# A change to a kernel

A Trainium2 kernel in raw Bass. Each change is traced through the code before it is run; then its result is given, and at the end why.

## The inputs

The reference program's inputs, by name, type and shape:

~~~text
x: float32 [6250, 512]
src: int32 [100000]
dst: int32 [100000]
L0_gnn_t_emb: float32 [256]
L0_gnn_W: float32 [512, 512]
L0_gnn_b: float32 [512]
L0_gnn_Wt: float32 [256, 512]
L0_gnn_bt: float32 [512]
L1_gnn_Wl1: float32 [512, 512]
L1_gnn_Wr1: float32 [512, 512]
L1_gnn_b1: float32 [512]
L1_gnn_Wl2: float32 [512, 512]
L1_gnn_Wr2: float32 [512, 512]
L1_gnn_b2: float32 [512]
~~~

## The kernel

This version passes the check below. Parts that the changes do not touch are left out, as marked.

~~~python
import concourse.bass as bass
from concourse import mybir
from contextlib import ExitStack
def gnn_resnorm(nc, x, src, dst, t_emb, w0, b0, wt, bt, wl1t, wr1t, b1, wl2t, wr2t, b2, out):
    fp32, bf16 = mybir.dt.float32, mybir.dt.bfloat16
    i32, i16 = mybir.dt.int32, mybir.dt.int16
    ALU, ACT = mybir.AluOpType, mybir.ActivationFunctionType
    N, D = x.shape
    E = src.shape[0]
    P = 128
    T = -(-N // P)
    TAIL = N - (T - 1) * P
    KD = D // P
# ... lines 14 to 16 left out
    WT = 2 * T
    WIN_BITS = 127
    assert WT + 1 <= WIN_BITS
    CH = 2
    GROUP = CH * P
    SLOTS = 8
    HR = 4
    FRONT = SLOTS * GROUP
    REAL = -(-(FRONT + E) // GROUP)
    NBLK = -(-REAL // SLOTS)
    NG = NBLK * SLOTS
    assert NBLK % 2 == 0
    STEP = 2 * FRONT
    NC = NG * CH
    QC = 8
    CQ = NC // QC
# ... lines 33 to 35 left out
    PR = 2
    HID = 2
    LAG = 3
# ... lines 39 to 45 stand in the diff
    CB = 4
    TX = T + 1
    WX = 2 * TX
    PAD = 20000
    MOST = FRONT + CAP * EC
# ... lines 51 to 57 stand in the diff
    assert DW * (-(-CCOLS // CB) + 1) <= BATCH_BITS
    XL = 2 + -(-(T - 2) // 8)
# ... lines 60 to 65 stand in the diff
    assert len(TWOS) == 7 * PAIRS
    HB = 34
    EPAD = NG * GROUP
    NB, BT = 7, T // 7
# ... lines 70 to 72 left out
    with ctx:
        def sb(name, shape, dt, scope=ctx):
            return scope.enter_context(nc.sbuf_tensor(name, shape, dt))
# ... lines 76 to 81 left out
        table0 = nc.dram_tensor("table0", [T * P, D], fp32, kind="Internal").ap()
        rows32 = [nc.dram_tensor(f"rows32_{n}", [T * P, D], fp32, kind="Internal").ap() for n in range(1, NL)]
        tables = [table0] + rows32
        X = sb("X", [P, T, D], fp32)
        idx_tab = sb("idx_tab", [P, (NBLK + 2) * SLOTS * CH], i16)
        dst_tab = sb("dst_tab", [P, NC], i16)
# ... lines 88 to 95 left out
        ones = sb("ones", [P, P], fp32)
# ... lines 97 to 99 left out
        zeros = sb("zeros", [P, P], bf16)
        dinv = sb("dinv", [P, T], fp32)
# ... lines 102 to 106 left out
        unsorted = sb("unsorted", [1, 8], i32)
        start_blk = sb("start_blk", [1, 1], i32)
        counts = sb("counts", [P, CTILES, P], i16)
        cbuf = sb("cbuf", [P, P], fp32)
# ... lines 111 to 116 stand in the diff
        dst_next = sb("dst_next", [P, EC], i32, early)
# ... lines 118 to 131 left out
        dst_f = sb("dst_f", [P, NC], fp32, mid)
        ended_f = sb("ended_f", [P, SB * P], fp32, mid)
        assert 4 * NC <= 4 * SLOTS * CH * H
        stage = sb("stage", [P, 2, BT, D], fp32, mid)
# ... lines 136 to 138 left out
        end_w = sb("end_w", [P, WX], fp32, mid)
# ... lines 140 to 156 left out
        dense_f = sb("dense_f", [1, 6, DW + 1], fp32, mid)
        dense_i = sb("dense_i", [1, 4, DW + 1], i32, mid)
# ... lines 159 to 165 stand in the diff
        sort = ExitStack()
# ... lines 167 to 172 left out
        before = sb("before", [P, P], fp32, sort)
# ... lines 174 to 187 left out
        src_f = sb("src_f", [P, QC, P], fp32, loads)
# ... lines 189 to 203 stand in the diff
        sum_ps = pb("sum_ps", [P, D], fp32)
        aggT_ps = pb("aggT_ps", [P, D], fp32)
        selfT_ps = pb("selfT_ps", [P, D], fp32)
        prod_ps = pb("prod_ps", [P, PR * D], fp32)
        root_ps = pb("root_ps", [P, D], fp32)
        iota_ps = pb("iota_ps", [P, D], fp32)
        dense_ps = pb("dense_ps", [P, D], fp32)
        hist_ps = root_ps
        dense_rng_ps = dense_ps
# ... lines 213 to 219 stand in the diff
            out_stored start_made ranges_ps ranges_made c_made c_used c_ready c_taken cbuf_ready dense_done last_sum ended_ps ended_copied base_ps rel_made b_loaded end_copied b2_added slot_claimed x_tail_zero""".split()
        names += """order_read order_ps order_known sort_loaded sort_consts sort_oh_made sort_ranked sort_placed
            sort_counted sort_scattered sort_taken sort_read sort_made sort_done""".split()
        S = {n: sem(n) for n in names}
# ... lines 224 to 227 left out
        def tile_of_x(t1):
            return X2[:, bass.ds(t1 * D - D, D)]
        def free_again(n, L, uses):
            return L * (n == SLOTS - 1) + 1 + uses
# ... lines 232 to 238 stand in the diff
        def each_block(eng, b0, L, part, step=1):
            begin = (NBLK - b0) * L
# ... lines 241 to 252 stand in the diff
            return prod_ps[:, bass.ds(((t1 + T * L) % PR) * D, D)]
# ... lines 254 to 263 left out
        def rooted_before(which, b):
            return nc.values_load_multi_w_load_instructions(
                rooted[0:1, bass.ds(b * (SLOTS // HR), SLOTS // HR + 1)], engines=[which], min_val=0, max_val=T + 1,
                skip_runtime_bounds_check_because="held between 0 and T + 1 when it is made")[1]
        def tile_at(w1, lag):
            return nc.s_assert_within(((w1 + 1) >> 1) - (lag + 1) // 2, 1, T, skip_runtime_bounds_check_because="the first windows are left out")
        def batches(eng, first, end, part):
            with eng.If(end > first):
                with eng.Fori(first & BATCH_BITS, end) as g:
                    part(g)
                eng.nop()
        def each(eng, first, end, part, most=WT):
            with eng.If(end > first):
                with eng.Fori(first & WIN_BITS, end) as w:
                    part(nc.s_assert_within(w + 1, 1, most, skip_runtime_bounds_check_because="a window or tile of the graph"))
                eng.nop()
# ... lines 280 to 289 left out
        def _(sp):
# ... lines 291 to 326 left out
            for k in range(KE):
                for row in range(2):
                    sp.dma_start(tcol[:, k, row:row + 1],
# ... lines 330 to 336 stand in the diff
            load_bias(b1)
            stored = (S["stage_stored0"], S["stage_stored1"])
# ... lines 339 to 345 stand in the diff
            sp.wait_ge(S["tabs_made"], 2)
            sp.wait_ge(S["b0_made"], 1)
# ... lines 348 to 358 stand in the diff
                t1 = nc.s_assert_within(t + 1, 1, T, skip_runtime_bounds_check_because="a tile of the graph")
                sp.wait_ge(S["h_ready"], t1)
                sp.wait_ge(S["h_stored"], t1 * 16 + 16 * (HID + LAG - 1))
                sp.dma_start(rows32[1][rows_of(t1), :], hidden(t1)).then_inc(S["h_stored"], 16)
# ... lines 363 to 374 left out
        def _(pool):
# ... lines 376 to 392 left out
            nc.gpsimd.iota(iota_row[:, :], [[1, P]], base=0, channel_multiplier=0,
                           allow_small_or_imprecise_dtypes=True).then_inc(S["consts_made"], 1)
            pool.wait_ge(S["consts_made"], 1)
            nc.gpsimd.affine_select(out=lifted[:, :], in_=lifted[:, :], compare_op=ALU.is_ge, fill=0.0, base=-CAP,
                                    pattern=[[0, 1]], channel_multiplier=1)
# ... lines 398 to 403 stand in the diff
                                    pattern=[[NODE, DW + 1]], channel_multiplier=-1)
            nc.gpsimd.iota(iota_s[:, :], [[P, SB]], base=0, channel_multiplier=1,
                           allow_small_or_imprecise_dtypes=True).then_inc(S["consts_made"], 1)
            pool.wait_ge(S["order_known"], 1)
            with pool.If(pool.value_load(unsorted[0:1, 0:1], min_val=0, max_val=EPAD) > 0):
# ... lines 409 to 414 left out
                with pool.Fori(0, EC) as c:
                    pool.wait_ge(S["sort_placed"], c + 1)
                    for k, rows in enumerate((src_rows, dst_rows)):
                        pool.sem_inc(S["sort_taken"], 1)
                        nc.gpsimd.indirect_dma_start(
                            out=rows.rearrange("g (e a) -> (g e) a", a=1),
                            out_offset=bass.IndirectOffsetOnAxis(ap=place_i[:, 0:1], axis=0),
                            in_=edge_val[:, k:k + 1], in_offset=None,
# ... lines 423 to 440 stand in the diff
                    pool.wait_ge(S["stage_stored1"], 16 * 3 * PAIRS)
# ... lines 442 to 461 left out
        def _(dve):
            v = nc.vector
            count = [0]
            def link(ins):
                count[0] += 1
                ins.then_inc(S["chain"], 1)
                dve.wait_ge(S["chain"], count[0])
# ... lines 469 to 502 left out
            v.tensor_scalar(dinv[:, :], deg[:, :], 1.0, None, ALU.add).then_inc(S["deg_made"], 1)
# ... lines 504 to 581 left out
            link(v.tensor_scalar(pick[:, SB + 1, 0:T], end_g[:, :].rearrange("p (t h) -> p t h", h=2)[:, :, 1],
# ... lines 583 to 611 stand in the diff
                v.tensor_copy(bin_row[0:1, :], selfT_ps[0:1, :]).then_inc(S["b0_made"], 1)
            def tile_end_counts():
                dve.wait_ge(S["ended_ps"], 1)
                v.tensor_copy(ended[0:1, 1:1 + NG], hist_ps[0:1, 0:NG])
                v.tensor_copy(rooted[0:1, 1:2 + NW], aggT_ps[0:1, 0:1 + NW])
                v.tensor_copy(halves[0:1, 1:2 + NW], aggT_ps[0:1, P:P + 1 + NW])
                v.tensor_copy(ended_f[0:1, :], hist_ps[0:1, 0:SB * P]).then_inc(S["ended_copied"], 1)
            def column_numbers():
                dve.wait_ge(S["tabs_made"], 2)
                link(v.tensor_copy(iota_ps[:, 0:H], iota_row[:, 0:H]))
            def relative_targets():
# ... lines 623 to 629 left out
# ... lines 630 to 650 stand in the diff
                dve.wait_ge(S["c_used"], g + 1)
                v.tensor_tensor(oh_src[:, bass.ds((g & 1) * P, P), :], iota_row[:, :].unsqueeze(2).to_broadcast([P, P, CB]),
# ... lines 653 to 665 stand in the diff
                    dve.wait_ge(S["root_ready"], r + (T + 1) * (L - 1))
                    if L == 1:
                        v.tensor_tensor(tile_of_x(prev), root_ps[:, :], b_all[:, :],
                                        ALU.add).then_inc(S["root_added"], 1)
                    else:
                        v.tensor_tensor(tile_of_x(prev), b_all[:, :], tile_of_x(prev),
                                        ALU.add).then_inc(S["b2_added"], 1)
                        dve.wait_ge(S["b2_added"], prev)
                        v.tensor_tensor(tile_of_x(prev), root_ps[:, :], tile_of_x(prev),
                                        ALU.add).then_inc(S["root_added"], 1)
                dve.nop()
# ... lines 677 to 697 left out
                    v.tensor_tensor(agg[0:H, :], sum_ps[0:H, :], half_sum[:, :], ALU.add).then_inc(S["agg_ready"], 1)
# ... lines 699 to 703 left out
                    v.tensor_tensor(agg[:, :], dense_ps[:, :], agg[:, :], ALU.add).then_inc(S["agg_ready"], 1)
                with dve.Else():
                    dve.wait_ge(S["half_taken"], w1 + WT * L)
                    v.tensor_tensor(agg[H:P, :], sum_ps[0:H, :], half_sum[:, :], ALU.add).then_inc(S["agg_ready"], 1)
# ... lines 708 to 721 left out
            for L in range(NL):
# ... lines 723 to 752 left out
                def groups(i, b):
                    ends = halves_before(mybir.EngineType.DVE, b)
                    if L > 0:
                        rounds = rooted_before(mybir.EngineType.DVE, b)
# ... lines 757 to 762 stand in the diff
                if L == 0:
                    half_block(0, bass.ds(b0 * (SLOTS * CH), HR * CH), slot_read[HR - 1], free_again(HR - 1, L, 0))
# ... lines 765 to 770 stand in the diff
# ... lines 771 to 784 left out
        def _(act):
# ... lines 786 to 791 stand in the diff
            act.wait_ge(S["consts_made"], 1)
            a.activation(sqsum[:, 0:1], eps[:, 0:1], ACT.Sqrt)
            act.wait_ge(S["deg_made"], 1)
            a.activation(dinv[:, :], dinv[:, :], ACT.Sqrt).then_inc(S["deg_made"], 1)
            act.wait_ge(S["deg_made"], 3)
            act.wait_ge(S["x_loaded"], 16 * XL)
            def edge_tables():
                act.wait_ge(S["src_ps"], 1)
                a.activation(idx_tab[:, 0:4 * CQ], tmp_ps[0][:, 0:4 * CQ], ACT.Copy)
                a.activation(idx_tab[:, 4 * CQ:NC], tmp_ps[1][:, 0:NC - 4 * CQ], ACT.Copy).then_inc(S["tabs_made"], 1)
# ... lines 802 to 841 stand in the diff
            def take_transposed(L, t1):
                act.wait_ge(S["aggT_done"], t1 + (T * L + 1))
                a.activation(aggT[:, :], aggT_ps[:, :], ACT.Copy).then_inc(S["aggT_ready"], 1)
# ... lines 845 to 851 stand in the diff
# ... lines 852 to 857 left out
            def own_rows(L, r):
# ... lines 859 to 870 stand in the diff
                act.wait_ge(S["mean_ready"], t1 + (ends + LAG))
                a.activation(junk, tile_of_x(t1), ACT.Square, bias=column(sums, t1),
                             accum_out=column(sqsum, t1)).then_inc(S["squares_made"], 1)
# ... lines 874 to 880 left out
            for L in range(NL):
                if L == 1:
                    act.wait_ge(S["x_stored"], 16 * T)
                elif L == 2:
# ... lines 885 to 910 stand in the diff
                else:
# ... lines 912 to 919 stand in the diff
        def _(pe):
            mm = nc.tensor.matmul
            def clear(bank, cols):
                return mm(bank[:, 0:cols], zeros[:, :], zeros[:, 0:1].to_broadcast([P, cols]), start=True, stop=False,
                          skip_group_check=True)
# ... lines 925 to 936 left out
            def count(b, half):
                pe.wait_ge(S["oh_ready"], b + 1)
                for c in range(HB):
                    last = mm(hist_ps[:, 0:TX], oh_lo[:, half, :, c], oh_hi[:, half, :, c], start=False, stop=False,
                              skip_group_check=True)
                last.then_inc(S["oh_used"], 1)
# ... lines 943 to 981 left out
            mm(selfT_ps[0:2, :], ones[0:2, 0:2], bin_row[0:2, :], start=False, stop=True).then_inc(S["bias_ps"], 1)
            pe.wait_ge(S["b0_made"], 1)
            mm(selfT_ps[:, :], ones[0:1, :], bin_row[0:1, :], start=True, stop=True).then_inc(S["b0_all_ps"], 1)
# ... lines 985 to 1007 stand in the diff
# ... lines 1008 to 1029 left out
            def weigh(L, t1, half):
                if half == 0:
                    pe.wait_ge(S["wl_loaded"], 16 * (L + 1))
# ... lines 1033 to 1039 stand in the diff
            def add_chunk(of, n, j, fresh):
                return mm(sum_ps[j * H:(j + 1) * H, :], of[:, j, :], raw[:, n, j, :], start=fresh, stop=False,
                          skip_group_check=True)
            def after_sums():
# ... lines 1044 to 1050 stand in the diff
                pe.wait_ge(S["root_added"], r + (T * (L - 1) + LAG))
                pe.wait_ge(S["selfT_ready"], r + (T + 2) * (L - 1))
                by_weights(root_ps[:, :], selfT, 1, S["root_ready"])
                pe.wait_ge(S["self_loaded"], (r + (own_loads(L) + L - 1)) * 16)
                pe.wait_ge(S["cbuf_ready"], r + (counts_read(L) + 1))
                add_dense(selfbuf[:, :], False)
# ... lines 1057 to 1068 stand in the diff
                                               ident[:, :])
                last.then_inc(S["selfT_done"], 1)
            clear(sum_ps, D)
# ... lines 1072 to 1079 stand in the diff
                    if L == 1:
# ... lines 1081 to 1084 left out
                    else:
# ... lines 1086 to 1098 stand in the diff
                        pe.wait_ge(S["oh_made"], i * (SLOTS // HR) + (n // HR + 1))
                    pe.wait_ge(slot_full[n], i * (16 * CH) + 16 * CH)
# ... lines 1101 to 1136 left out
~~~

## The check

Each version is built for the chip and then run in the instruction-level simulator with its race detector on. The run must end, and the outputs must be finite and agree with the reference within bounds. A version can fail by a data race, a semaphore race, a deadlock, NaN or inf, wrong values, a read of memory that it has not written, or a refusal by the build. The simulator fills memory that was never written with NaN and refuses most reads of bytes that still belong to an earlier tile.

## Change 1, to the kernel above

~~~diff
--- before.py
+++ after.py
@@ -39,7 +39,7 @@
     FIN_AT, DEV_AT, NORM_AT = 3, 4, 6
     NL = 3
     EC = -(-E // P)
-    CAP = 32
+    CAP = 23
     NODE = 4
     DW = P // NODE
     KEYS = NODE * T
@@ -51,7 +51,6 @@
     B0MAX = 2 * (MOST // STEP)
     CCOLS = -(-MOST // P) + CB
     CTILES = T + 3
-    EARLY_STAGES = 8
     BATCH_BITS = 2 ** 11 - 1
     BLOCK_BITS = 255
     assert NL * NBLK <= BLOCK_BITS
@@ -60,6 +59,10 @@
     SORT_GAP = 3600
     ROUND_HALVES = 62
     assert MOST < 2 ** 15 and ROUND_HALVES + (SLOTS // HR) * B0MAX < NW
+    COUNT_BLOCKS = DW // 2
+    DENSE_BLOCKS = -(-T // 2)
+    OWN0 = 2 * DENSE_BLOCKS
+    assert COUNT_BLOCKS + DENSE_BLOCKS + B0MAX < NBLK and OWN0 + 1 < CTILES
     GMAX = DW * (-(-CCOLS // CB) + 1)
     TWOS = [(t, min(2, T // 7 - t % (T // 7))) for t in range(T) if t % (T // 7) % 2 == 0]
     PAIRS = len(TWOS) // 7
@@ -111,6 +114,7 @@
         lifted = sb("lifted", [P, 1], fp32)
         dense_first = sb("dense_first", [1, DW + 1], i32)
         dense_shift = sb("dense_shift", [1, DW + 1], i32)
+        key_base = sb("key_base", [P, DW], fp32)
         idx_ring = sb("idx_ring", [P, 2 * SLOTS * CH], i32)
         early = ExitStack()
         dst_nat = sb("dst_nat", [P, EC], i32, early)
@@ -159,7 +163,18 @@
         mid.close()
         oh = sb("oh", [P, SLOTS, CH, H], fp32)
         oh_next = sb("oh_next", [P, CH, H], fp32)
-        W = sb("W", [P, 2, KD, D], fp32)
+        W_left = sb("W_left", [P, KD, D], fp32)
+        dense = ExitStack()
+        src_i = sb("src_i", [P, CCOLS], i32, dense)
+        part_i = sb("part_i", [P, CCOLS], i32, dense)
+        hi_f = sb("hi_f", [P, CCOLS], fp32, dense)
+        src_lo = sb("src_lo", [P, CCOLS], bf16, dense)
+        key = sb("key", [P, CCOLS], fp32, dense)
+        oh_key = sb("oh_key", [P, 2 * KEYS, CB], bf16, dense)
+        oh_src = sb("oh_src", [P, 2 * P, CB], bf16, dense)
+        dense.close()
+        W_right = sb("W_right", [P, KD, D], fp32)
+        W = (W_left, W_right)
         agg = sb("agg", [P, D], fp32)
         aggT = sb("aggT", [P, D], fp32)
         half_sum = sb("half_sum", [H, D], fp32)
@@ -189,15 +204,6 @@
         drow_f = sb("drow_f", [P, QC, P], fp32, loads)
         loads.close()
         raw = sb("raw", [P, SLOTS, CH, D], fp32)
-        dense = ExitStack()
-        src_i = sb("src_i", [P, CCOLS], i32, dense)
-        part_i = sb("part_i", [P, CCOLS], i32, dense)
-        hi_f = sb("hi_f", [P, CCOLS], fp32, dense)
-        src_lo = sb("src_lo", [P, CCOLS], bf16, dense)
-        key = sb("key", [P, CCOLS], fp32, dense)
-        oh_key = sb("oh_key", [P, 2 * KEYS, CB], bf16, dense)
-        oh_src = sb("oh_src", [P, 2 * P, CB], bf16, dense)
-        dense.close()
         hbuf = sb("hbuf", [P, HID, D], fp32)
         selfT = sb("selfT", [P, D], fp32)
         selfbuf = sb("selfbuf", [P, D], fp32)
@@ -213,7 +219,7 @@
         tmp_ps = [prod_ps[:, n * D:(n + 1) * D] for n in range(PR)] + [iota_ps, sum_ps[:, 0:D]]
         names = """edges_copied pad_made dst_loaded x_loaded consts_made oh_ready oh_used hist_done deg_made
             total_ps rows_loaded rows_cast src_ps dst_ps tabs_made loads_done bias_ps b0_made b0_all_ps bias_made x_biased ended_made
-            staged_act staged_pool stage_stored0 stage_stored1 wl_loaded wr_loaded chain oh_made
+            staged_act staged_dve stage_stored0 stage_stored1 wl_loaded wr_loaded chain oh_made
             self_loaded sum_ready half_taken agg_ready aggT_done aggT_ready prod_ready prod_read next_made next_used
             own_added selfT_done selfT_ready root_ready root_added root_taken
             mean_ready squares_made rstd_ready norm_ready x_stored h_stored h_ready x_reloaded idx_copied
@@ -232,7 +238,7 @@
         def rows_of(t1):
             return bass.ds((t1 % T) * P, P)
         def counts_read(L):
-            return (0, T, 2 * T + 3)[L]
+            return (0, OWN0, OWN0 + T + 3)[L]
         def first_block(eng):
             eng.wait_ge(S["start_made"], 1)
             return eng.value_load(start_blk[0:1, 0:1], min_val=0, max_val=B0MAX)
@@ -241,12 +247,21 @@
             with eng.Fori(begin & BLOCK_BITS, begin + (NBLK - b0), step) as i:
                 part(i, nc.s_assert_within(i + (b0 - begin), 0, NBLK - 1,
                                            skip_runtime_bounds_check_because="the blocks from the first one on"))
-        def dense_bounds(which, table, q):
+        def dense_bounds(which, table, w):
             return nc.values_load_multi_w_load_instructions(
-                table[0:1, q * 8:q * 8 + 9], engines=[which], min_val=(0 if table is dense_first else -CB * GMAX),
+                table[0:1, bass.ds(w, 2)], engines=[which], min_val=(0 if table is dense_first else -CB * GMAX),
                 max_val=GMAX, skip_runtime_bounds_check_because="counts of batches, bounded by the capped number of edges")[1]
+        def early_blocks(eng, i, count_part, dense_part):
+            with eng.If(i < COUNT_BLOCKS):
+                count_part(nc.s_assert_within(i, 0, COUNT_BLOCKS - 1, skip_runtime_bounds_check_because="asked just here"))
+            with eng.Else():
+                with eng.If(i < COUNT_BLOCKS + DENSE_BLOCKS):
+                    dense_part(nc.s_assert_within((i - COUNT_BLOCKS) & 31, 0, DENSE_BLOCKS - 1,
+                                                  skip_runtime_bounds_check_because="asked just here"))
+                eng.nop()
+            eng.nop()
         def own_loads(L):
-            return (0, 0, T + 2, 2 * T + 5)[L]
+            return (0, OWN0, OWN0 + T + 2, OWN0 + 2 * T + 5)[L]
         def column(per_node, t1):
             return per_node[:, bass.ds(t1 - 1, 1)]
         def product(L, t1):
@@ -330,7 +345,7 @@
                                  t_emb[k * P:(k + 1) * P].rearrange("(p a) -> p a", a=1)).then_inc(S["loads_done"], 16)
             sp.dma_start(late_wt[:, :, :], wt.rearrange("(k p) d -> p k d", p=P)).then_inc(S["loads_done"], 16)
             def load_weights(n, w, done):
-                sp.dma_start(W[:, n, :, :], w.rearrange("(k p) d -> p k d", p=P)).then_inc(S[done], 16)
+                sp.dma_start(W[n][:, :, :], w.rearrange("(k p) d -> p k d", p=P)).then_inc(S[done], 16)
             def load_bias(row):
                 sp.dma_start(b_all[:, :], row.rearrange("(a d) -> a d", a=1).to_broadcast([P, D])
                              ).then_inc(S["b_loaded"], 16)
@@ -339,7 +354,7 @@
             for n, (first, many) in enumerate(TWOS):
                 b, k = first // BT, first % BT
                 sp.wait_ge(S["staged_act"], n + 1)
-                sp.wait_ge(S["staged_pool"], first + many - n - 1)
+                sp.wait_ge(S["staged_dve"], first + many - n - 1)
                 row = (first + 1) % T * P
                 sp.dma_start(table0[row:row + many * P, :].rearrange("(t p) d -> p t d", p=P),
                              stage[:, b % 2, k:k + many, :]).then_inc(stored[b % 2], 16)
@@ -348,11 +363,16 @@
             sp.wait_ge(S["stage_stored0"], 16 * 4 * PAIRS)
             sp.wait_ge(S["stage_stored1"], 16 * 3 * PAIRS)
             load_weights(0, w0, "wl_loaded")
-            load_weights(1, wr1t, "wr_loaded")
-            with sp.Fori(0, T) as t:
+            def store_x(t):
                 t1 = nc.s_assert_within(t + 1, 1, T, skip_runtime_bounds_check_because="a tile of the graph")
                 sp.wait_ge(S["norm_ready"], t1)
                 sp.dma_start(rows32[0][rows_of(t1), :], tile_of_x(t1)).then_inc(S["x_stored"], 16)
+            with sp.Fori(0, T // 2) as t:
+                store_x(t)
+            sp.wait_ge(S["c_taken"], DW + 2)
+            load_weights(1, wr1t, "wr_loaded")
+            with sp.Fori(T // 2, T) as t:
+                store_x(t)
             load_weights(0, wl1t, "wl_loaded")
             sp.wait_ge(S["x_stored"], 16 * T)
             with sp.Fori(0, T) as t:
@@ -398,6 +418,8 @@
             nc.gpsimd.affine_select(out=ident[:, :], in_=ident[:, :], compare_op=ALU.not_equal, fill=1.0, base=0,
                                     pattern=[[-1, P]], channel_multiplier=1).then_inc(S["consts_made"], 1)
             pool.wait_ge(S["hist_done"], 1)
+            nc.gpsimd.iota(key_base[:, :], [[KEYS, DW]], base=-P * T, channel_multiplier=0,
+                           allow_small_or_imprecise_dtypes=True)
             nc.gpsimd.iota(iota_w[:, :], [[1, WX]], base=0, channel_multiplier=0,
                            allow_small_or_imprecise_dtypes=True)
             nc.gpsimd.affine_select(out=node_mask[:, :], in_=ones[:, 0:DW + 1], compare_op=ALU.is_gt, fill=0.0, base=0,
@@ -423,18 +445,10 @@
                             bounds_check=last_edge, oob_is_err=False).then_inc(S["sort_scattered"], 16)
                 pool.wait_ge(S["sort_done"], 2)
             pool.nop()
-            pool.wait_ge(S["deg_made"], 3)
-            pool.wait_ge(S["x_loaded"], 16 * XL)
-            for n, (first, many) in enumerate(TWOS):
-                b = first // BT
-                if b >= 2 and first % BT == 0:
-                    pool.wait_ge((S["stage_stored0"], S["stage_stored1"])[b % 2], 16 * PAIRS * (b // 2))
-                if many == 2:
-                    t = first + 1
-                    nc.gpsimd.tensor_scalar(stage[:, b % 2, t % BT, :], X[:, t, :], dinv[:, t:t + 1], None,
-                                            ALU.mult).then_inc(S["staged_pool"], 1)
             b0 = first_block(pool)
             pool.wait_ge(S["b0_all_ps"], 1)
+            pool.wait_ge(S["ranges_made"], 1)
+            pool.wait_ge(S["tabs_made"], 2)
             for L in range(NL):
                 if L == 0:
                     pool.wait_ge(S["stage_stored0"], 16 * 4 * PAIRS)
@@ -583,29 +597,6 @@
                                  half_last[:, :], 0.0, ALU.is_le, ALU.add, accum_out=ended_t[:, :]))
             link(v.tensor_scalar(rooted_w[:, 0:1], ended_t[:, :], 1.0, rooted_w[:, 1:2], ALU.add, ALU.max))
             v.tensor_tensor(rooted_w[:, 0:1], rooted_w[:, 0:1], rooted_f[:, 1:2], ALU.min).then_inc(S["ended_made"], 1)
-            dve.wait_ge(S["ranges_ps"], 1)
-            whole = dense_f[0:1, 0, :]
-            pos = dense_f[0:1, 1, :]
-            link(v.tensor_scalar(whole[:, 0:1], unsorted[0:1, 0:1], 1.0, None, ALU.min))
-            link(v.tensor_scalar(whole[:, 1:2], whole[:, 0:1], -1.0, 1.0, ALU.mult, ALU.add))
-            link(v.tensor_scalar(pos[:, :], dense_rng_ps[0:1, 0:DW + 1], whole[:, 1:2], None, ALU.mult))
-            v.tensor_scalar(whole[:, 2:3], end_w[0:1, 1:2], whole[:, 0:1], None, ALU.mult)
-            link(v.tensor_scalar(dense_i[:, 0, :], pos[:, :], float(FRONT), None, ALU.add))
-            link(v.tensor_scalar(dense_f[0:1, 2, :], pos[:, :], whole[:, 2:3], float(FRONT + P - 1), ALU.add, ALU.add))
-            v.tensor_copy(dense_i[:, 1, :], dense_f[0:1, 2, :])
-            link(v.tensor_scalar(dense_i[:, 2, :], dense_i[:, 0, :], 7, None, ALU.arith_shift_right))
-            link(v.tensor_scalar(dense_i[:, 3, :], dense_i[:, 1, :], 7, None, ALU.arith_shift_right))
-            link(v.tensor_tensor(dense_i[:, 1, 0:DW], dense_i[:, 3, 1:DW + 1], dense_i[:, 2, 0:DW], ALU.subtract))
-            link(v.tensor_scalar(dense_i[:, 0, 0:DW], dense_i[:, 1, 0:DW], CB - 1, None, ALU.add))
-            link(v.tensor_scalar(dense_i[:, 1, 0:DW], dense_i[:, 0, 0:DW], 2, None, ALU.arith_shift_right))
-            link(v.tensor_copy(dense_f[0:1, 3, 0:DW], dense_i[:, 1, 0:DW]))
-            v.memset(dense_f[0:1, 4, 0:1], 0.0)
-            link(v.tensor_tensor_scan(dense_f[0:1, 4, 1:DW + 1], ones[0:1, 0:DW], dense_f[0:1, 3, 0:DW], 0.0, ALU.mult,
-                                      ALU.add))
-            v.tensor_copy(dense_first[:, :], dense_f[0:1, 4, :])
-            link(v.tensor_copy(dense_f[0:1, 5, :], dense_i[:, 2, :]))
-            v.scalar_tensor_tensor(dense_shift[:, :], dense_f[0:1, 4, :], float(-CB), dense_f[0:1, 5, :], ALU.mult,
-                                   ALU.add).then_inc(S["ranges_made"], 1)
             def biases():
                 dve.wait_ge(S["bias_ps"], 1)
                 dve.wait_ge(S["consts_made"], 2)
@@ -630,21 +621,59 @@
                 v.tensor_scalar(dst_rel[:, 0:NC], dst_f[:, :], -1.0, float(H), ALU.max,
                                 ALU.min).then_inc(S["rel_made"], 1)
                 dve.wait_ge(S["rel_made"], 1)
-            dve.wait_ge(S["tabs_made"], 2)
-            link(v.tensor_copy(src_i[:, :], idx_tab[:, 0:CCOLS]))
-            link(v.tensor_scalar(part_i[:, :], src_i[:, :], 7, None, ALU.arith_shift_right))
-            link(v.tensor_copy(hi_f[:, :], part_i[:, :]))
-            link(v.scalar_tensor_tensor(key[:, :], dst_f[:, 0:CCOLS], float(T), hi_f[:, :], ALU.mult, ALU.add))
-            link(v.tensor_scalar(part_i[:, :], src_i[:, :], P - 1, None, ALU.bitwise_and))
-            link(v.tensor_copy(src_lo[:, :], part_i[:, :]))
-            tile_end_counts()
-            column_numbers()
+            def ranges():
+                dve.wait_ge(S["ranges_ps"], 1)
+                whole = dense_f[0:1, 0, :]
+                pos = dense_f[0:1, 1, :]
+                link(v.tensor_scalar(whole[:, 0:1], unsorted[0:1, 0:1], 1.0, None, ALU.min))
+                link(v.tensor_scalar(whole[:, 1:2], whole[:, 0:1], -1.0, 1.0, ALU.mult, ALU.add))
+                link(v.tensor_scalar(pos[:, :], dense_rng_ps[0:1, 0:DW + 1], whole[:, 1:2], None, ALU.mult))
+                v.tensor_scalar(whole[:, 2:3], end_w[0:1, 1:2], whole[:, 0:1], None, ALU.mult)
+                link(v.tensor_scalar(dense_i[:, 0, :], pos[:, :], float(FRONT), None, ALU.add))
+                link(v.tensor_scalar(dense_f[0:1, 2, :], pos[:, :], whole[:, 2:3], float(FRONT + P - 1), ALU.add, ALU.add))
+                v.tensor_copy(dense_i[:, 1, :], dense_f[0:1, 2, :])
+                link(v.tensor_scalar(dense_i[:, 2, :], dense_i[:, 0, :], 7, None, ALU.arith_shift_right))
+                link(v.tensor_scalar(dense_i[:, 3, :], dense_i[:, 1, :], 7, None, ALU.arith_shift_right))
+                link(v.tensor_tensor(dense_i[:, 1, 0:DW], dense_i[:, 3, 1:DW + 1], dense_i[:, 2, 0:DW], ALU.subtract))
+                link(v.tensor_scalar(dense_i[:, 0, 0:DW], dense_i[:, 1, 0:DW], CB - 1, None, ALU.add))
+                link(v.tensor_scalar(dense_i[:, 1, 0:DW], dense_i[:, 0, 0:DW], 2, None, ALU.arith_shift_right))
+                link(v.tensor_copy(dense_f[0:1, 3, 0:DW], dense_i[:, 1, 0:DW]))
+                v.memset(dense_f[0:1, 4, 0:1], 0.0)
+                link(v.tensor_tensor_scan(dense_f[0:1, 4, 1:DW + 1], ones[0:1, 0:DW], dense_f[0:1, 3, 0:DW], 0.0, ALU.mult,
+                                          ALU.add))
+                v.tensor_copy(dense_first[:, :], dense_f[0:1, 4, :])
+                link(v.tensor_copy(dense_f[0:1, 5, :], dense_i[:, 2, :]))
+                v.scalar_tensor_tensor(dense_shift[:, :], dense_f[0:1, 4, :], float(-CB), dense_f[0:1, 5, :], ALU.mult,
+                                       ALU.add).then_inc(S["ranges_made"], 1)
+            dve.wait_ge(S["x_loaded"], 16 * XL)
+            for n, (first, many) in enumerate(TWOS):
+                b = first // BT
+                if b >= 2 and first % BT == 0:
+                    dve.wait_ge((S["stage_stored0"], S["stage_stored1"])[b % 2], 16 * PAIRS * (b // 2))
+                if many == 2:
+                    t = first + 1
+                    v.tensor_scalar(stage[:, b % 2, t % BT, :], X[:, t, :], dinv[:, t:t + 1], None,
+                                    ALU.mult).then_inc(S["staged_dve"], 1)
+                if n == 8:
+                    ranges()
+                if n == 10:
+                    tile_end_counts()
+                if n == 16:
+                    biases()
+                if n == 20:
+                    column_numbers()
             relative_targets()
             b0 = first_block(dve)
             v.tensor_copy(dst_rel[:, NC:NC + SLOTS * CH], dst_rel[:, bass.ds(b0 * (SLOTS * CH), SLOTS * CH)]
                           ).then_inc(S["rel_made"], 1)
             dve.wait_ge(S["rel_made"], 2)
-            biases()
+            def dense_columns():
+                link(v.tensor_copy(src_i[:, :], idx_tab[:, 0:CCOLS]))
+                link(v.tensor_scalar(part_i[:, :], src_i[:, :], 7, None, ALU.arith_shift_right))
+                link(v.tensor_copy(hi_f[:, :], part_i[:, :]))
+                link(v.scalar_tensor_tensor(key[:, :], dst_tab[:, 0:CCOLS], float(T), hi_f[:, :], ALU.mult, ALU.add))
+                link(v.tensor_scalar(part_i[:, :], src_i[:, :], P - 1, None, ALU.bitwise_and))
+                link(v.tensor_copy(src_lo[:, :], part_i[:, :]))
             def dense_batch(w, g, shift):
                 c = nc.s_assert_within(g * CB + shift, 0, CCOLS - CB,
                                        skip_runtime_bounds_check_because="a batch of the columns with the dense edges")
@@ -653,13 +682,12 @@
                                 src_lo[:, bass.ds(c, CB)].unsqueeze(1).to_broadcast([P, P, CB]), ALU.is_equal)
                 v.scalar_tensor_tensor(
                     oh_key[:, bass.ds((g & 1) * KEYS, KEYS), :], iota_key[:, :].unsqueeze(2).to_broadcast([P, KEYS, CB]),
-                    float(KEYS * w - P * T), key[:, bass.ds(c, CB)].unsqueeze(1).to_broadcast([P, KEYS, CB]),
+                    key_base[:, bass.ds(w, 1)], key[:, bass.ds(c, CB)].unsqueeze(1).to_broadcast([P, KEYS, CB]),
                     ALU.add, ALU.is_equal).then_inc(S["c_made"], 1)
-            for q in range(DW // 8):
-                first = dense_bounds(mybir.EngineType.DVE, dense_first, q)
-                shift = dense_bounds(mybir.EngineType.DVE, dense_shift, q)
-                for k in range(8):
-                    batches(dve, first[k], first[k + 1], lambda g: dense_batch(q * 8 + k, g, shift[k]))
+            def count_edges(i, half):
+                first = dense_bounds(mybir.EngineType.DVE, dense_first, i * 2 + half)
+                shift = dense_bounds(mybir.EngineType.DVE, dense_shift, i * 2 + half)
+                batches(dve, first[0], first[1], lambda g: dense_batch(i * 2 + half, g, shift[0]))
             def own_rows(L, r):
                 with dve.If(r > 1):
                     prev = nc.s_assert_within(r - 1, 1, T, skip_runtime_bounds_check_because="round 1 is left out")
@@ -757,6 +785,11 @@
                     for half in range(2):
                         if L > 0:
                             each(dve, rounds[half], rounds[half + 1], lambda r: own_rows(L, r), T + 1)
+                        else:
+                            with dve.If(i < COUNT_BLOCKS):
+                                count_edges(nc.s_assert_within(i, 0, COUNT_BLOCKS - 1,
+                                                               skip_runtime_bounds_check_because="asked just here"), half)
+                            dve.nop()
                         each(dve, ends[half], ends[half + 1], window_end)
                         half_block(1 - half, bass.ds(b * (SLOTS * CH) + (half + 1) * HR * CH, HR * CH),
                                    slot_read[(SLOTS - 1, HR - 1)[half]], i + free_again((SLOTS - 1, HR - 1)[half], L, half))
@@ -765,6 +798,7 @@
                     dve.wait_ge(S["b0_all_ps"], 1)
                     dve.wait_ge(S["stage_stored0"], 16 * 4 * PAIRS)
                     dve.wait_ge(S["stage_stored1"], 16 * 3 * PAIRS)
+                    dense_columns()
                 if L == 1:
                     dve.wait_ge(S["x_stored"], 16 * T)
                 elif L == 2:
@@ -786,6 +820,7 @@
             a = nc.scalar
             act.sem_inc(S["h_stored"], 16 * (HID + LAG))
             act.sem_inc(S["aggT_ready"], LAG)
+            act.sem_inc(S["c_taken"], 2)
             act.sem_inc(S["squares_made"], LAG)
             act.sem_inc(S["root_taken"], LAG)
             load_columns(act, dst_next, 1)
@@ -802,40 +837,43 @@
                 act.wait_ge(S["dst_ps"], 1)
                 a.activation(dst_f[:, 0:4 * CQ], tmp_ps[2][:, 0:4 * CQ], ACT.Copy)
                 a.activation(dst_f[:, 4 * CQ:NC], tmp_ps[3][:, 0:NC - 4 * CQ], ACT.Copy).then_inc(S["tabs_made"], 1)
-            def take_counts(w):
-                act.wait_ge(S["c_ready"], w + 1)
-                of_nodes = prod_ps[:, w % 2 * D:w % 2 * D + KEYS].rearrange("p (n h) -> p h n", n=NODE)
-                a.activation(counts[:, 0:T - 1, w * NODE:(w + 1) * NODE], of_nodes[:, 1:T, :], ACT.Copy)
-                a.activation(counts[:, T - 1:T, w * NODE:(w + 1) * NODE], of_nodes[:, 0:1, :],
-                             ACT.Copy).then_inc(S["c_taken"], 1)
             for n, (first, many) in enumerate(TWOS):
                 b = first // BT
                 if b >= 2 and first % BT == 0:
                     act.wait_ge((S["stage_stored0"], S["stage_stored1"])[b % 2], 16 * PAIRS * (b // 2))
                 a.activation(stage[:, b % 2, first % BT, :], X[:, first, :], ACT.Copy,
                              scale=dinv[:, first:first + 1]).then_inc(S["staged_act"], 1)
-                if n == EARLY_STAGES:
+                if n == 15:
                     edge_tables()
-                    act.wait_ge(S["tabs_made"], 1)
-                    b0 = first_block(act)
-                    a.activation(idx_tab[:, NC:NC + 2 * SLOTS * CH], idx_tab[:, bass.ds(b0 * (SLOTS * CH), 2 * SLOTS * CH)],
-                                 ACT.Copy).then_inc(S["tabs_made"], 1)
-                elif n > EARLY_STAGES:
-                    for w in range((n - EARLY_STAGES - 1) * DW // (len(TWOS) - EARLY_STAGES - 1),
-                                   (n - EARLY_STAGES) * DW // (len(TWOS) - EARLY_STAGES - 1)):
-                        take_counts(w)
+            act.wait_ge(S["tabs_made"], 1)
+            b0 = first_block(act)
+            a.activation(idx_tab[:, NC:NC + 2 * SLOTS * CH], idx_tab[:, bass.ds(b0 * (SLOTS * CH), 2 * SLOTS * CH)],
+                         ACT.Copy).then_inc(S["tabs_made"], 1)
             act.wait_ge(S["tabs_made"], 3)
             def next_indices(to_half, of_block):
                 a.activation(idx_ring[:, bass.ds(to_half * (SLOTS * CH), SLOTS * CH)],
                              idx_tab[:, bass.ds(of_block * (SLOTS * CH), SLOTS * CH)],
                              ACT.Copy).then_inc(S["idx_copied"], 1)
-            def next_counts(t1, L):
+            def next_counts(t1):
                 a.activation(cbuf[:, :], counts[:, :, :].rearrange("p t n -> p (t n)")[:, bass.ds(t1 * P - P, P)], ACT.Copy,
-                             scale=column(dinv, t1) if L == 0 else 1.0).then_inc(S["cbuf_ready"], 1)
+                             scale=1.0).then_inc(S["cbuf_ready"], 1)
             for blk in range(2):
                 next_indices(blk, b0 + blk)
-            act.wait_ge(S["c_taken"], DW)
-            next_counts(1, 0)
+            def take_counts(w, of):
+                act.wait_ge(S["c_ready"], w + 1)
+                of_nodes = of[:, 0:KEYS].rearrange("p (n h) -> p h n", n=NODE)
+                a.activation(counts[:, 0:T - 1, bass.ds(w * NODE, NODE)], of_nodes[:, 1:T, :], ACT.Copy)
+                a.activation(counts[:, T - 1:T, bass.ds(w * NODE, NODE)], of_nodes[:, 0:1, :],
+                             ACT.Copy).then_inc(S["c_taken"], 1)
+            def next_tile(t1):
+                act.dma_start(selfbuf[:, :], table0[rows_of(t1), :]).then_inc(S["self_loaded"], 16)
+                next_counts(t1)
+            def first_counts():
+                act.wait_ge(S["c_taken"], DW + 2)
+                next_tile(1)
+            def tile_ahead(done):
+                act.wait_ge(S["dense_done"], done)
+                next_tile(nc.s_assert_within(done + 1, 1, OWN0, skip_runtime_bounds_check_because="a tile or an empty one"))
             act.wait_ge(S["b0_made"], 1)
             act.wait_ge(S["stage_stored0"], 16 * 4 * PAIRS)
             act.wait_ge(S["stage_stored1"], 16 * 3 * PAIRS)
@@ -845,7 +883,7 @@
             def take_own(L):
                 act.wait_ge(S["selfT_done"], (T + 2) * (L - 1) + 1)
                 a.activation(selfT[:, :], selfT_ps[:, :], ACT.Copy).then_inc(S["selfT_ready"], 1)
-                next_counts(2, L)
+                next_counts(2)
             def window_end(L, w1):
                 act.wait_ge(S["sum_ready"], w1 + WT * L)
                 a.activation(half_sum[:, :], sum_ps[H:P, :], ACT.Copy).then_inc(S["half_taken"], 1)
@@ -859,12 +897,7 @@
                 act.wait_ge(S["selfT_done"], r + ((T + 2) * (L - 1) + 1))
                 a.activation(selfT[:, :], selfT_ps[:, :], ACT.Copy).then_inc(S["selfT_ready"], 1)
                 act.dma_start(selfbuf[:, :], rows32[L - 1][rows_of(r + 2), :]).then_inc(S["self_loaded"], 16)
-                next_counts(nc.s_assert_within(r + 2, 1, CTILES, skip_runtime_bounds_check_because="two tiles ahead"), L)
-            def first_layer_counts(r):
-                with act.If(r < T):
-                    act.wait_ge(S["dense_done"], r)
-                    next_counts(nc.s_assert_within(r + 1, 1, T, skip_runtime_bounds_check_because="not the last tile"), 0)
-                act.nop()
+                next_counts(nc.s_assert_within(r + 2, 1, CTILES, skip_runtime_bounds_check_because="two tiles ahead"))
             def deviation(L, t1):
                 ends = L // 2 * T
                 junk = selfT[:, :] if L == 0 else hbuf[:, 0, :]
@@ -885,26 +918,44 @@
                     act.wait_ge(S["h_stored"], 16 * (T + HID + LAG))
                 if L > 0:
                     act.dma_start(selfbuf[:, :], rows32[L - 1][2 * P:3 * P, :]).then_inc(S["self_loaded"], 16)
+                def counts_of_half(i, half):
+                    def taken(i):
+                        take_counts(i * 2 + half, (root_ps, dense_ps)[half])
+                        if half == 1:
+                            with act.If(i > COUNT_BLOCKS - 2):
+                                first_counts()
+                            act.nop()
+                    def ahead(d):
+                        if half == 0:
+                            tile_ahead(d * 2 + 1)
+                        else:
+                            with act.If(d < DENSE_BLOCKS - 1):
+                                tile_ahead(d * 2 + 2)
+                            act.nop()
+                    early_blocks(act, i, taken, ahead)
                 def groups(i, b):
                     ends = halves_before(mybir.EngineType.Activation, b)
-                    rounds = rooted_before(mybir.EngineType.Activation, b)
+                    if L > 0:
+                        rounds = rooted_before(mybir.EngineType.Activation, b)
                     for half in range(2):
-                        each(act, rounds[half], rounds[half + 1],
-                             first_layer_counts if L == 0 else lambda r: own_rows(L, r), T + 1)
+                        if L > 0:
+                            each(act, rounds[half], rounds[half + 1], lambda r: own_rows(L, r), T + 1)
+                        else:
+                            counts_of_half(i, half)
                         each(act, ends[half], ends[half + 1], lambda w1: window_end(L, w1))
                     act.wait_ge(slot_full[SLOTS - 1], i * (16 * CH) + 16 * CH)
                     next_indices(i & 1, b + 2)
                 each_block(act, b0, L, groups)
                 if L == 1:
                     act.wait_ge(S["root_ready"], T + 2)
-                    act.dma_start(W[:, 1, :, :], wr2t.rearrange("(k p) d -> p k d", p=P)).then_inc(S["wr_loaded"], 16)
+                    act.dma_start(W[1][:, :, :], wr2t.rearrange("(k p) d -> p k d", p=P)).then_inc(S["wr_loaded"], 16)
                     act.wait_ge(S["root_added"], T + 1 + LAG)
                     act.dma_start(b_all[:, :], b2.rearrange("(a d) -> a d", a=1).to_broadcast([P, D])
                                   ).then_inc(S["b_loaded"], 16)
                     act.wait_ge(S["h_stored"], 16 * (1 + HID + LAG))
                     act.wait_ge(S["self_loaded"], 16 * own_loads(2))
                     act.dma_start(selfbuf[:, :], rows32[1][P:2 * P, :]).then_inc(S["self_loaded"], 16)
-                    next_counts(1, 2)
+                    next_counts(1)
                     rectify(L, T - 1)
                     rectify(L, T)
                     take_own(2)
@@ -912,8 +963,8 @@
                     deviation(L, T - 1)
                     deviation(L, T)
                     if L == 0:
-                        act.wait_ge(S["dense_done"], T)
-                        next_counts(1, 1)
+                        act.wait_ge(S["dense_done"], OWN0)
+                        next_counts(1)
                         take_own(1)
             act.wait_ge(S["self_loaded"], 16 * own_loads(3))
         @block.tensor
@@ -985,23 +1036,19 @@
             pe.wait_ge(S["tabs_made"], 2)
             b0 = first_block(pe)
             pe.wait_ge(S["ranges_made"], 1)
-            def count_pairs(w, g):
+            pe.wait_ge(S["rel_made"], 1)
+            def count_pairs(bank, g):
                 pe.wait_ge(S["c_made"], g + 1)
                 for c in range(CB):
-                    last = mm(prod_ps[:, w % 2 * D:w % 2 * D + KEYS], oh_src[:, bass.ds((g & 1) * P, P), c],
+                    last = mm(bank[:, 0:KEYS], oh_src[:, bass.ds((g & 1) * P, P), c],
                               oh_key[:, bass.ds((g & 1) * KEYS, KEYS), c], start=False, stop=False, skip_group_check=True)
                 last.then_inc(S["c_used"], 1)
-            for q in range(DW // 8):
-                first = dense_bounds(mybir.EngineType.PE, dense_first, q)
-                for k in range(8):
-                    w = q * 8 + k
-                    if w >= 2:
-                        pe.wait_ge(S["c_taken"], w - 1)
-                    clear(prod_ps[:, w % 2 * D:(w % 2 + 1) * D], KEYS)
-                    batches(pe, first[k], first[k + 1], lambda g: count_pairs(w, g))
-                    mm(prod_ps[:, w % 2 * D:w % 2 * D + 1], zeros[:, :], zeros[:, 0:1], start=False, stop=True,
-                       skip_group_check=True).then_inc(S["c_ready"], 1)
-            pe.wait_ge(S["c_taken"], DW)
+            def count_window(w, bank, first, end):
+                pe.wait_ge(S["c_taken"], w + 1)
+                clear(bank, KEYS)
+                batches(pe, first, end, lambda g: count_pairs(bank, g))
+                mm(bank[:, 0:1], zeros[:, :], zeros[:, 0:1], start=False, stop=True,
+                   skip_group_check=True).then_inc(S["c_ready"], 1)
             def window_end(L, n, w1):
                 win = w1 + WT * L
                 with pe.If((w1 & 1) > 0):
@@ -1033,7 +1080,7 @@
                     pe.wait_ge(S["prod_read"], t1 + (T * L + LAG))
                     pe.wait_ge(S["aggT_ready"], t1 + (T * L + LAG))
                 for k in range(half * KD // 2, (half + 1) * KD // 2):
-                    last = mm(product(L, t1), aggT[:, k * P:(k + 1) * P], W[:, 0, k, :], start=(k == 0),
+                    last = mm(product(L, t1), aggT[:, k * P:(k + 1) * P], W[0][:, k, :], start=(k == 0),
                               stop=(k == KD - 1))
                 if half == 1:
                     last.then_inc(S["prod_ready"], 1)
@@ -1044,7 +1091,7 @@
                 return mm(sum_ps[:, 0:1], zeros[:, :], zeros[:, 0:1], start=False, stop=False, skip_group_check=True)
             def by_weights(out_ps, xT, n, done):
                 for k in range(KD):
-                    last = mm(out_ps, xT[:, k * P:(k + 1) * P], W[:, n, k, :], start=(k == 0),
+                    last = mm(out_ps, xT[:, k * P:(k + 1) * P], W[n][:, k, :], start=(k == 0),
                               stop=(k == KD - 1))
                 last.then_inc(done, 1)
             def own_rows(L, r):
@@ -1057,12 +1104,18 @@
                 transpose_own(selfbuf)
             def add_dense(rows, fresh):
                 return mm(dense_ps[:, :], cbuf[:, :], rows, start=fresh, stop=False, skip_group_check=True)
-            def first_layer_dense(r):
-                with pe.If(r < T):
-                    t1 = nc.s_assert_within(r + 1, 1, T, skip_runtime_bounds_check_because="not the last tile")
-                    pe.wait_ge(S["cbuf_ready"], t1)
-                    add_dense(tile_of_x(t1), False).then_inc(S["dense_done"], 1)
-                pe.nop()
+            def first_layer_dense(d, half):
+                t1 = d * 2 + (1 + half)
+                pe.wait_ge(S["self_loaded"], t1 * 16)
+                pe.wait_ge(S["cbuf_ready"], t1)
+                if half == 0:
+                    with pe.If(d > 0):
+                        add_dense(selfbuf[:, :], False).then_inc(S["dense_done"], 1)
+                    with pe.Else():
+                        add_dense(selfbuf[:, :], True).then_inc(S["dense_done"], 1)
+                    pe.nop()
+                else:
+                    add_dense(selfbuf[:, :], False).then_inc(S["dense_done"], 1)
             def transpose_own(rows):
                 for k in range(KD):
                     last = nc.tensor.transpose(selfT_ps[:, k * P:(k + 1) * P], rows[:, k * P:(k + 1) * P],
@@ -1072,8 +1125,6 @@
             for L in range(NL):
                 if L == 0:
                     pe.wait_ge(S["b0_made"], 1)
-                    pe.wait_ge(S["cbuf_ready"], 1)
-                    add_dense(X[:, 0, :], True).then_inc(S["dense_done"], 1)
                 else:
                     pe.wait_ge(S["wr_loaded"], 16 * L)
                     pe.wait_ge(S["cbuf_ready"], counts_read(L) + 1)
@@ -1086,13 +1137,22 @@
                         pe.wait_ge(S["self_loaded"], (own_loads(2) + 1) * 16)
                         add_dense(selfbuf[:, :], True)
                         transpose_own(selfbuf)
+                def first_layer_half(i, half):
+                    def count(i):
+                        first = nc.values_load_multi_w_load_instructions(
+                            dense_first[0:1, bass.ds(i * 2 + half, 2)], engines=[mybir.EngineType.PE], min_val=0, max_val=GMAX,
+                            skip_runtime_bounds_check_because="counts of batches, bounded by the capped number of edges")[1]
+                        count_window(i * 2 + half, (root_ps, dense_ps)[half], first[0], first[1])
+                    early_blocks(pe, i, count, lambda d: first_layer_dense(d, half))
                 def groups(i, b):
                     ends = ended_before(mybir.EngineType.PE, b * SLOTS, SLOTS)
-                    rounds = rooted_before(mybir.EngineType.PE, b)
+                    if L > 0:
+                        rounds = rooted_before(mybir.EngineType.PE, b)
                     for n in range(SLOTS):
-                        if n % HR == 0:
-                            each(pe, rounds[n // HR], rounds[n // HR + 1],
-                                 first_layer_dense if L == 0 else lambda r: own_rows(L, r), T + 1)
+                        if n % HR == 0 and L > 0:
+                            each(pe, rounds[n // HR], rounds[n // HR + 1], lambda r: own_rows(L, r), T + 1)
+                        elif n % HR == 0:
+                            first_layer_half(i, n // HR)
                         group(i, n, ends[n], ends[n + 1])
                 def group(i, n, first, end):
                     if n % HR == 0:
~~~

### Trace

1. Hunks in order.
   - CAP goes 32→23, and EARLY_STAGES goes.
   - COUNT_BLOCKS, DENSE_BLOCKS and OWN0 arrive with asserts. SBUF `key_base` is added.
   - `W` is split into `W_left` and `W_right`. The dense scratch moves from under `hbuf`/`selfT`/`selfbuf` to under `W_right`.
   - `staged_pool` becomes `staged_dve`. The offsets in `counts_read` and `own_loads` change, and `dense_bounds` becomes dynamic. `early_blocks` is new.
   - SP: the `W_right` load waits for `c_taken`. Pool: the staging is dropped.
   - DVE: ranges, biases and tables are interleaved with staging. `dense_columns` reads `dst_tab`, and counting moves into layer 0's blocks.
   - ACT: counts are taken in the blocks, and `selfbuf` is loaded from `table0`.
   - PE: counting uses `root_ps`/`dense_ps`, then the dense adds read `selfbuf`.

2. Sizes. The printed shapes fit E=100000, EC=782, T=49, D=512 and NBLK=50; this is an inference. MOST = 2048+23·782 = 20034, so B0MAX = 2·4 = 8. COUNT_BLOCKS = 16, DENSE_BLOCKS = 25, and 16+25+8 = 49 < 50. OWN0 = 50 and 51 < CTILES = 52. The shortest layer 0 has 42 blocks and the last dense block is i=40, so every count and add is reached. `(i - COUNT_BLOCKS) & 31` holds 0..24.

3. Does the dense scratch fit under `W_right`, which is 4·512·4 = 8192 bytes? CCOLS = 157+4 = 161. Four tensors of 644 bytes make 2576. `src_lo` takes 322, `oh_key` 2·196·4·2 = 3136, and `oh_src` 2048. The sum is 8082, and 8084 with 4-byte alignment. If each tensor were padded to 32 bytes, it would be 4·672+352+3136+2048 = 8224, which puts the tail of `oh_src` on the first 32 bytes of `agg`. DVE would then overwrite `agg` while PE may still have to transpose it. The padding of `nc.sbuf_tensor` is not printed and the Trainium skill does not say. This stays open as a risk.

4. When is `W_right` written? SP does `sp.wait_ge(S["c_taken"], DW + 2)`, which is 34. ACT adds 2 at the start and 1 per window, so 34 means that window 31 is taken. Each take follows `c_ready`, which follows PE's reads of `oh_key`/`oh_src`, which follow DVE's `c_made`. All users of the scratch are done. `W_left` lies below the scratch and is loaded earlier without touching it.

5. The scratch also covers bytes of `mid`, such as `stage`. `dense_columns()` comes after the waits on `stage_stored0`, `stage_stored1` and `b0_all_ps`. `dst_f` is itself in `mid` and was turned relative, so the key now reads `dst_tab`. Is that written with absolute targets? Its writer is in no printed line. It cannot be `dst_rel`, which has NC+SLOTS·CH columns against NC. It is a persistent i16 table, and targets below 6272 fit it. Not decidable from the printed lines.

6. `key_base[:, bass.ds(w, 1)]` as scalar: an fp32 [P,1] pointer, legal on the Vector engine. Its value is 196·w−6272, equal to the old immediate `KEYS * w - P * T`; w=31 gives −196. Pool writes it after `hist_done` and before later `consts_made` increments.

7. Staging on DVE. For n=0, SP wants `staged_dve` ≥ 0+2−0−1 = 1. For n=3 (first 6, many 1) it wants 3. Both match the increments. At n=8 DVE waits for `stage_stored0` ≥ 64, batch 0. `dinv` is finished before this in DVE's own stream with links between. The old explicit `deg_made` wait belonged to Pool.

8. Can the interleaving lock? ACT calls `edge_tables()` at n=15. It got there with `stage_stored1` ≥ 64, which needs DVE only up to n=7. DVE waits for `tabs_made` ≥ 2 only at n=20, in `column_numbers`. Before that, n=20 needs batch 3 stored, whose last ACT part is n=15, issued just before the tables. `biases` at n=16 needs `bias_ps`. PE's lines before it are left out, but nothing ACT does up to n=15 depends on DVE past n=7. No cycle shows.

9. Count banks. `root_ps` is `hist_ps` and `dense_ps` is `dense_rng_ps`. PE waits for `ranges_made` ≥ 1 and `rel_made` ≥ 1; the latter comes in `relative_targets`, after DVE's last read of `hist_ps`. Then window w waits for `c_taken` ≥ w+1: w=0 and w=1 pass on the initial 2, and w=2 needs 3, the take of w=0 from `root_ps`. At w=31, `c_taken` ≥ 32 is the take of w=29. Each bank is read by ACT before PE clears it again, so no bank is shared at one time.

10. Order of the three engines in block i. DVE makes batches for half 0, then does windows and one-hots. PE counts half 0, runs slots 0–3, then counts half 1. DVE reaches the half 1 batches after half 0's windows, whose sums PE issued before its half 1 count. ACT takes half 0 before its windows. In the counting, PE's only backward wait is on a take one block earlier. No cycle.

11. Dense adds. After w=31, `first_counts` waits for 34 and issues `next_tile(1)`: `self_loaded` 16, `cbuf_ready` 1. PE at d=0 half 0 has t1=1, waits for 16 and 1, and adds with `fresh` True into `dense_ps`, already emptied by the take of w=31. ACT `tile_ahead(1)` waits for `dense_done` ≥ 1, then loads tile 2. Middle, d=12: t1=25, 26, with loads of 26 and 27. Last, d=24: half 0 loads tile 50, half 1 loads none, and PE adds t1=50. One DMA is in flight at a time, so each multiple of 16 is unambiguous.

12. Values. Tile t1 comes from `table0` rows `(t1 % T) * P`, where SP put X tile t1−1 already scaled by `dinv`; hence `scale=1.0`. Counts index t1−1 holds source tile t1 % T. Tile 50 reads rows of tile 1 against counts index 49, which `take_counts` does not write. It must be zero, as the spare tiles up to CTILES that `own_rows` reads; the fill is in left-out lines.

13. Later layers. L=1 wants `cbuf_ready` 51: 50 made in layer 0 plus `next_counts(1)` after `dense_done` ≥ 50. `own_loads(1)` = 50, and the first L=1 load makes 51·16, matching r=1. L=2 shifts by the same amount. The first L=1 DMA into `selfbuf` follows the `dense_done` wait, so PE's last read is over.

14. DVE reads `dense_first` and `dense_shift` through its own loads. `column_numbers` links after `ranges`, which orders the writes.

15. Weighing. No printed line gives a certain fault. The riskiest new access is the load into `W_right` over the scratch, closed by `sp.wait_ge(S["c_taken"], DW + 2)`. The tail of `oh_src` against `agg` (a race if tensors are padded) and the contents of `dst_tab` remain as doubts. The forecast is a pass, with a data race as the next likeliest result.

Verdict before the run: it passes the check (chance of passing: 64 in 100).

### Result

The version failed with a data race.

~~~text
RaceCondition: Single-core race (core 0)
WRITE(oh_src) without proper synchronization with prior op WRITE(agg) which is DVE instruction #181, but this WRITE is only synchronized with DVE instructions through #178.
Prior Instruction I-1550 : DVE TensorTensor wait:S[half_taken]>=R[DVE_tmp_1523] out=[dt.float32@agg_set:[[512, 64], [1, 512]]] in=[dt.float32@sum_ps_set:[[512, 64], [1, 512]], dt.float32@half_sum_set:[[512, 64], [1, 512]]] op=AluOpType.add  update:S[agg_ready]++1
Current Instruction I-1211 : DVE TensorTensor out=[dt.bfloat16@oh_src_set:R[DVE_tmp_1228][[1024, 128], [1, 512]]] in=[dt.bfloat16@iota_row_set:[[128, 128], [1, 128], [0, 4]], dt.bfloat16@src_lo_set:R[DVE_tmp_1218][[161, 128], [0, 128], [1, 4]]] op=AluOpType.is_equal 
~~~

## Trying a fix

Step 3 found this: the padded case holds. The current instruction's `oh_src` write meets `agg`, DVE #181, while synchronized only through #178; its `src_lo` step of 161 confirms `CCOLS`. The scratch must lose 32 bytes; holding `key` in place of `hi_f` needs no added SBUF.

~~~diff
--- before.py
+++ after.py
@@ -168,5 +168,4 @@
         src_i = sb("src_i", [P, CCOLS], i32, dense)
         part_i = sb("part_i", [P, CCOLS], i32, dense)
-        hi_f = sb("hi_f", [P, CCOLS], fp32, dense)
         src_lo = sb("src_lo", [P, CCOLS], bf16, dense)
         key = sb("key", [P, CCOLS], fp32, dense)
@@ -671,6 +670,6 @@
                 link(v.tensor_copy(src_i[:, :], idx_tab[:, 0:CCOLS]))
                 link(v.tensor_scalar(part_i[:, :], src_i[:, :], 7, None, ALU.arith_shift_right))
-                link(v.tensor_copy(hi_f[:, :], part_i[:, :]))
-                link(v.scalar_tensor_tensor(key[:, :], dst_tab[:, 0:CCOLS], float(T), hi_f[:, :], ALU.mult, ALU.add))
+                link(v.tensor_copy(key[:, :], part_i[:, :]))
+                link(v.scalar_tensor_tensor(key[:, :], dst_tab[:, 0:CCOLS], float(T), key[:, :], ALU.mult, ALU.add))
                 link(v.tensor_scalar(part_i[:, :], src_i[:, :], P - 1, None, ALU.bitwise_and))
                 link(v.tensor_copy(src_lo[:, :], part_i[:, :]))
~~~

Without `hi_f` the padded scratch is 8224 - 672 = 7552 bytes, inside the 8192 of `W_right`, so `oh_src` ends before `agg`. The update of `key` reads and writes the same elements, and `link` orders it after the copy. The contents of `dst_tab`, the later load of `W_right` and the dense adds may still hide a second fault. A pass is likelier than not. Chance of passing: 77 in 100.

The patched version passed the check.

The pass confirms that dropping `hi_f` (644 bytes as declared, 672 if rounded) ends the overlap; the patched version was not run on a chip. It does not prove the 32-byte rounding, and T = 49 in the sum stays inferred. The patch cures the fault, adds no wait and gives up no part of the change, only the separate copy in `hi_f`. The margin is now 640 bytes by that sum, and an assert bounding the scratch by `W_right` is still worth adding.

## Why change 1 failed

The race rule decides: two writes of the same bytes on DVE need a wait that covers the first, and queue order alone did not count. A chip would likely be harmed (not run): no printed wait makes the `oh_src` write follow PE's read of `agg`, and engines keep no order without semaphores by the Trainium skill's "The Big Picture". Formerly the scratch lay from `hbuf` on, and all counting ended before layer 0.

The trace in hindsight. Step 3 formed the padded sum and named `agg`, then left it: "This stays open as a risk". Step 15 weighed it below a pass and said that no printed line gives a certain fault. The forecast thus leaned on the packed sum. The printed shapes leave 110 bytes over seven tensors, five of them with sizes (644 and 322) that no 32-byte rounding keeps, so any such rounding breaks the fit. No printed assert bounds the scratch by `W_right`.

Step 3 also thought mainly of PE's later read. The reported pair is two DVE writes, visible in the order of `each(dve, ends[half], ends[half + 1], window_end)` and the next half's `count_edges`. Step 4 is right about `W_right`, but `c_taken` guards nothing in `agg`. The doubts of steps 5 and 12, `dst_tab` and the spare counts tile, also stand in the patched version, which passed, and proved no fault there.

To carry over. When scratch is laid under a live buffer by closing a scope, add its tensors with each size rounded up by the allocator, and if that rounding is not known and the margin is only some bytes per tensor, treat the next buffer as possibly overlapped until an assert on the addresses or sizes settles it. Then check whether that neighbour is in use during the scratch's new lifetime.
